# Time-mix phase: the clipping of the scan-step and distance arguments moves from the vector engine to the scalar engine

A Trainium2 kernel in raw Bass, reviewed for correctness before it was run.

## The reference

~~~python
import numpy as np
import jax
import jax.numpy as jnp
def _softmax(x, axis=-1):
    return jax.nn.softmax(x, axis=axis)
def _gelu(x):
    return jax.nn.gelu(x, approximate=True)
def _silu(x):
    return jax.nn.silu(x)
def _sigmoid(x):
    return jax.nn.sigmoid(x)
def _layernorm(x, axis=-1, eps=1e-05):
    m = jnp.mean(x, axis=axis, keepdims=True)
    v = jnp.var(x, axis=axis, keepdims=True)
    return (x - m) / jnp.sqrt(v + eps)
def _scatter_add(tgt, idx, src, axis=0):
    return tgt.at[idx].add(src)
def _segment_sum(src, seg, n):
    return jax.ops.segment_sum(src, seg, n)
kernel_name = 'mk_sandwich_d2_jaxref_r8_994ced'
def setup_inputs(seed: int=0):
    np.random.seed(seed)
    _w = jnp.asarray
    def _L0_attn_setup():
        import jax, jax.numpy as jnp
        import numpy as np
        from jax import lax
        D_MODEL = 128
        B, T = (4, 256)
        LN_EPS = 1e-05
        def _ln(x, w, b):
            mu = jnp.mean(x, axis=-1, keepdims=True)
            var = jnp.mean((x - mu) ** 2, axis=-1, keepdims=True)
            return (x - mu) * lax.rsqrt(var + LN_EPS) * w + b
        def _wkv(u, k, v):
            Bb, Tt, C = k.shape
            def step(carry, kv):
                aa, bb = carry
                kk, vv = kv
                p = jnp.maximum(bb, u + kk)
                e1 = jnp.exp(bb - p)
                e2 = jnp.exp(u + kk - p)
                out = (e1 * aa + e2 * vv) / (e1 + e2)
                p2 = jnp.maximum(bb, kk)
                e1b = jnp.exp(bb - p2)
                e2b = jnp.exp(kk - p2)
                return ((e1b * aa + e2b * vv, p2 + jnp.log(e1b + e2b)), out)
            init = (jnp.zeros((Bb, C), k.dtype), jnp.zeros((Bb, C), k.dtype))
            _, outs = lax.scan(step, init, (jnp.swapaxes(k, 0, 1), jnp.swapaxes(v, 0, 1)))
            return jnp.swapaxes(outs, 0, 1)
        key = jax.random.key(seed)
        ks = jax.random.split(key, 12)
        C = D_MODEL
        s = 0.02
        return {'x': jax.random.normal(ks[0], (B, T, C), jnp.float32), 'time_decay': jax.random.normal(ks[1], (C,), jnp.float32), 'time_first': jax.random.normal(ks[2], (C,), jnp.float32) * 0.5, 'time_shift': jax.random.normal(ks[3], (1, 1, C), jnp.float32) * 0.1, 'Wk': jax.random.normal(ks[4], (C, C), jnp.float32) * s, 'Wv': jax.random.normal(ks[5], (C, C), jnp.float32) * s, 'Wr': jax.random.normal(ks[6], (C, C), jnp.float32) * s, 'Wck': jax.random.normal(ks[7], (4 * C, C), jnp.float32) * s, 'Wcv': jax.random.normal(ks[8], (C, 4 * C), jnp.float32) * s, 'Wcr': jax.random.normal(ks[9], (C, C), jnp.float32) * s, 'ln1_w': jnp.ones((C,), jnp.float32), 'ln1_b': jnp.zeros((C,), jnp.float32), 'ln2_w': jnp.ones((C,), jnp.float32), 'ln2_b': jnp.zeros((C,), jnp.float32)}
    _L0_attn_in = _L0_attn_setup()
    def _L0_ffn_setup():
        import jax, jax.numpy as jnp
        import numpy as np
        D_IN, D_HID = (128, 512)
        def _ternary(key, shape):
            return jax.random.randint(key, shape, -1, 2).astype(jnp.float32)
        def _tlin(x, w, s):
            return jnp.einsum('bsi,oi->bso', x, w) * s
        key = jax.random.key(seed)
        ks = jax.random.split(key, 12)
        inv = lambda fan: 1.0 / np.sqrt(fan).astype(np.float32)
        return {'x': jax.random.normal(ks[0], (4, 256, D_IN), dtype=jnp.float32), 'w1_w': _ternary(ks[1], (D_HID, D_IN)), 'w1_s': jax.random.uniform(ks[2], (D_HID,), dtype=jnp.float32) * inv(D_IN), 'w2_w': _ternary(ks[3], (D_HID, D_IN)), 'w2_s': jax.random.uniform(ks[4], (D_HID,), dtype=jnp.float32) * inv(D_IN), 'h1_w': _ternary(ks[5], (D_HID, D_HID)), 'h1_s': jax.random.uniform(ks[6], (D_HID,), dtype=jnp.float32) * inv(D_HID), 'h2_w': _ternary(ks[7], (D_HID, D_HID)), 'h2_s': jax.random.uniform(ks[8], (D_HID,), dtype=jnp.float32) * inv(D_HID), 'w3_w': _ternary(ks[9], (D_IN, D_HID)), 'w3_s': jax.random.uniform(ks[10], (D_IN,), dtype=jnp.float32) * inv(D_HID)}
    _L0_ffn_in = _L0_ffn_setup()
    def _L1_attn_setup():
        import jax, jax.numpy as jnp
        import numpy as np
        B, S, H = (1, 256, 128)
        INTER, K, DST, DTR = (256, 4, 16, 64)
        def _ssm(dA, dBu, C):
            xs = (jnp.moveaxis(dA, 1, 0), jnp.moveaxis(dBu, 1, 0), jnp.moveaxis(C, 1, 0))
            state0 = jnp.zeros(dA.shape[:1] + dA.shape[2:], dA.dtype)
            def step(state, inp):
                Ai, dBui, Ci = inp
                state = Ai * state + dBui
                y = jnp.einsum('bhd,bd->bh', state, Ci)
                return (state, y)
            _, ys = jax.lax.scan(step, state0, xs)
            return jnp.moveaxis(ys, 0, 1)
        key = jax.random.key(seed)
        ks = jax.random.split(key, 10)
        sc = 0.02
        return {'x': jax.random.normal(ks[0], (B, S, H), jnp.float32), 'W_in': jax.random.normal(ks[1], (H, 2 * INTER), jnp.float32) * sc, 'conv_w': jax.random.normal(ks[2], (K, 1, INTER), jnp.float32) * sc, 'conv_b': jax.random.normal(ks[3], (INTER,), jnp.float32) * sc, 'W_x': jax.random.normal(ks[4], (INTER, DTR + 2 * DST), jnp.float32) * sc, 'W_dt': jax.random.normal(ks[5], (DTR, INTER), jnp.float32) * sc, 'b_dt': jax.random.normal(ks[6], (INTER,), jnp.float32) * sc, 'A_log': jax.random.normal(ks[7], (INTER, DST), jnp.float32) * sc, 'D': jax.random.normal(ks[8], (INTER,), jnp.float32) * sc, 'W_out': jax.random.normal(ks[9], (INTER, H), jnp.float32) * sc}
    _L1_attn_in = _L1_attn_setup()
    def _L1_ffn_setup():
        import jax, jax.numpy as jnp
        import numpy as np
        HIDDEN = 128
        FFN = 512
        NUM_EXPERTS = 8
        TOP_K = 2
        BATCH, SEQ = (2, 256)
        key = jax.random.key(seed)
        ks = jax.random.split(key, 6)
        s_h = 1.0 / np.sqrt(HIDDEN)
        s_f = 1.0 / np.sqrt(FFN)
        return {'hidden_states': jax.random.normal(ks[0], (BATCH, SEQ, HIDDEN), jnp.float32), 'gate_w': jax.random.uniform(ks[1], (HIDDEN, NUM_EXPERTS), jnp.float32, -s_h, s_h), 'gate_b': jax.random.uniform(ks[2], (NUM_EXPERTS,), jnp.float32, -s_h, s_h), 'w1': jax.random.uniform(ks[3], (NUM_EXPERTS, HIDDEN, FFN), jnp.float32, -s_h, s_h), 'w3': jax.random.uniform(ks[4], (NUM_EXPERTS, HIDDEN, FFN), jnp.float32, -s_h, s_h), 'w2': jax.random.uniform(ks[5], (NUM_EXPERTS, FFN, HIDDEN), jnp.float32, -s_f, s_f)}
    _L1_ffn_in = _L1_ffn_setup()
    _d = {'L0_attn_x': _L0_attn_in['x'], 'L0_attn_time_decay': _L0_attn_in['time_decay'], 'L0_attn_time_first': _L0_attn_in['time_first'], 'L0_attn_time_shift': _L0_attn_in['time_shift'], 'L0_attn_Wk': _L0_attn_in['Wk'], 'L0_attn_Wv': _L0_attn_in['Wv'], 'L0_attn_Wr': _L0_attn_in['Wr'], 'L0_attn_Wck': _L0_attn_in['Wck'], 'L0_attn_Wcv': _L0_attn_in['Wcv'], 'L0_attn_Wcr': _L0_attn_in['Wcr'], 'L0_attn_ln1_w': _L0_attn_in['ln1_w'], 'L0_attn_ln1_b': _L0_attn_in['ln1_b'], 'L0_attn_ln2_w': _L0_attn_in['ln2_w'], 'L0_attn_ln2_b': _L0_attn_in['ln2_b'], 'L0_ffn_w1_w': _L0_ffn_in['w1_w'], 'L0_ffn_w1_s': _L0_ffn_in['w1_s'], 'L0_ffn_w2_w': _L0_ffn_in['w2_w'], 'L0_ffn_w2_s': _L0_ffn_in['w2_s'], 'L0_ffn_h1_w': _L0_ffn_in['h1_w'], 'L0_ffn_h1_s': _L0_ffn_in['h1_s'], 'L0_ffn_h2_w': _L0_ffn_in['h2_w'], 'L0_ffn_h2_s': _L0_ffn_in['h2_s'], 'L0_ffn_w3_w': _L0_ffn_in['w3_w'], 'L0_ffn_w3_s': _L0_ffn_in['w3_s'], 'L1_attn_W_in': _L1_attn_in['W_in'], 'L1_attn_conv_w': _L1_attn_in['conv_w'], 'L1_attn_conv_b': _L1_attn_in['conv_b'], 'L1_attn_W_x': _L1_attn_in['W_x'], 'L1_attn_W_dt': _L1_attn_in['W_dt'], 'L1_attn_b_dt': _L1_attn_in['b_dt'], 'L1_attn_A_log': _L1_attn_in['A_log'], 'L1_attn_D': _L1_attn_in['D'], 'L1_attn_W_out': _L1_attn_in['W_out'], 'L1_ffn_gate_w': _L1_ffn_in['gate_w'], 'L1_ffn_gate_b': _L1_ffn_in['gate_b'], 'L1_ffn_w1': _L1_ffn_in['w1'], 'L1_ffn_w3': _L1_ffn_in['w3'], 'L1_ffn_w2': _L1_ffn_in['w2']}
    _x0 = _d['L0_attn_x']
    _d['L0_attn_x'] = jax.random.normal(jax.random.fold_in(jax.random.key(seed), 1), (2, 2048, 128), dtype=_x0.dtype)
    del _x0
    return _d
def reference(L0_attn_x, L0_attn_time_decay, L0_attn_time_first, L0_attn_time_shift, L0_attn_Wk, L0_attn_Wv, L0_attn_Wr, L0_attn_Wck, L0_attn_Wcv, L0_attn_Wcr, L0_attn_ln1_w, L0_attn_ln1_b, L0_attn_ln2_w, L0_attn_ln2_b, L0_ffn_w1_w, L0_ffn_w1_s, L0_ffn_w2_w, L0_ffn_w2_s, L0_ffn_h1_w, L0_ffn_h1_s, L0_ffn_h2_w, L0_ffn_h2_s, L0_ffn_w3_w, L0_ffn_w3_s, L1_attn_W_in, L1_attn_conv_w, L1_attn_conv_b, L1_attn_W_x, L1_attn_W_dt, L1_attn_b_dt, L1_attn_A_log, L1_attn_D, L1_attn_W_out, L1_ffn_gate_w, L1_ffn_gate_b, L1_ffn_w1, L1_ffn_w3, L1_ffn_w2):
    def _L0_attn_ref(x, time_decay, time_first, time_shift, Wk, Wv, Wr, Wck, Wcv, Wcr, ln1_w, ln1_b, ln2_w, ln2_b):
        import jax, jax.numpy as jnp
        import numpy as np
        from jax import lax
        D_MODEL = 128
        B, T = (4, 256)
        LN_EPS = 1e-05
        def _ln(x, w, b):
            mu = jnp.mean(x, axis=-1, keepdims=True)
            var = jnp.mean((x - mu) ** 2, axis=-1, keepdims=True)
            return (x - mu) * lax.rsqrt(var + LN_EPS) * w + b
        def _wkv(u, k, v):
            Bb, Tt, C = k.shape
            def step(carry, kv):
                aa, bb = carry
                kk, vv = kv
                p = jnp.maximum(bb, u + kk)
                e1 = jnp.exp(bb - p)
                e2 = jnp.exp(u + kk - p)
                out = (e1 * aa + e2 * vv) / (e1 + e2)
                p2 = jnp.maximum(bb, kk)
                e1b = jnp.exp(bb - p2)
                e2b = jnp.exp(kk - p2)
                return ((e1b * aa + e2b * vv, p2 + jnp.log(e1b + e2b)), out)
            init = (jnp.zeros((Bb, C), k.dtype), jnp.zeros((Bb, C), k.dtype))
            _, outs = lax.scan(step, init, (jnp.swapaxes(k, 0, 1), jnp.swapaxes(v, 0, 1)))
            return jnp.swapaxes(outs, 0, 1)
        Bb, Tt, C = x.shape
        ts = time_shift
        h = _ln(x, ln1_w, ln1_b)
        x_shifted = jnp.concatenate([jnp.broadcast_to(ts, (Bb, 1, C)), h[:, :-1, :]], axis=1)
        xxx = h + (h - x_shifted) * ts
        k = jnp.einsum('btc,oc->bto', xxx, Wk)
        v = jnp.einsum('btc,oc->bto', xxx, Wv)
        r = jax.nn.sigmoid(jnp.einsum('btc,oc->bto', xxx, Wr))
        wkv = _wkv(time_first, k, v)
        x = x + r * wkv
        h2 = _ln(x, ln2_w, ln2_b)
        xx2 = jnp.concatenate([h2[:, -1:, :], h2[:, :-1, :]], axis=1)
        xxx2 = h2 + (xx2 - h2) * ts
        kc = jnp.einsum('btc,oc->bto', xxx2, Wck)
        rc = jax.nn.sigmoid(jnp.einsum('btc,oc->bto', xxx2, Wcr))
        vv = jnp.einsum('bth,ch->btc', jax.nn.relu(kc) ** 2, Wcv)
        return x + rc * vv
    def _L0_ffn_ref(x, w1_w, w1_s, w2_w, w2_s, h1_w, h1_s, h2_w, h2_s, w3_w, w3_s):
        import jax, jax.numpy as jnp
        import numpy as np
        D_IN, D_HID = (128, 512)
        def _ternary(key, shape):
            return jax.random.randint(key, shape, -1, 2).astype(jnp.float32)
        def _tlin(x, w, s):
            return jnp.einsum('bsi,oi->bso', x, w) * s
        h = jax.nn.silu(_tlin(x, w1_w, w1_s)) * _tlin(x, w2_w, w2_s)
        h = jax.nn.gelu(_tlin(h, h1_w, h1_s), approximate=False)
        h = jax.nn.gelu(_tlin(h, h2_w, h2_s), approximate=False)
        return _tlin(h, w3_w, w3_s)
    def _L1_attn_ref(x, W_in, conv_w, conv_b, W_x, W_dt, b_dt, A_log, D, W_out):
        import jax, jax.numpy as jnp
        import numpy as np
        B, S, H = (1, 256, 128)
        INTER, K, DST, DTR = (256, 4, 16, 64)
        def _ssm(dA, dBu, C):
            xs = (jnp.moveaxis(dA, 1, 0), jnp.moveaxis(dBu, 1, 0), jnp.moveaxis(C, 1, 0))
            state0 = jnp.zeros(dA.shape[:1] + dA.shape[2:], dA.dtype)
            def step(state, inp):
                Ai, dBui, Ci = inp
                state = Ai * state + dBui
                y = jnp.einsum('bhd,bd->bh', state, Ci)
                return (state, y)
            _, ys = jax.lax.scan(step, state0, xs)
            return jnp.moveaxis(ys, 0, 1)
        proj = x @ W_in
        raw, gate = jnp.split(proj, 2, axis=-1)
        conv = jax.lax.conv_general_dilated(raw, conv_w, window_strides=(1,), padding=[(K - 1, 0)], dimension_numbers=('NWC', 'WIO', 'NWC'), feature_group_count=INTER)
        h = jax.nn.silu(conv + conv_b)
        ssm_p = h @ W_x
        ts, Bmat, C = jnp.split(ssm_p, [DTR, DTR + DST], axis=-1)
        dt = jax.nn.softplus(ts @ W_dt + b_dt)
        A = -jnp.exp(A_log)
        dA = jnp.exp(dt[..., None] * A)
        dBu = dt[..., None] * Bmat[:, :, None, :] * h[..., None]
        y = _ssm(dA, dBu, C)
        y = y + h * D
        y = y * jax.nn.silu(gate)
        return y @ W_out
    def _L1_ffn_ref(hidden_states, gate_w, gate_b, w1, w3, w2):
        import jax, jax.numpy as jnp
        import numpy as np
        HIDDEN = 128
        FFN = 512
        NUM_EXPERTS = 8
        TOP_K = 2
        BATCH, SEQ = (2, 256)
        B, S, D = hidden_states.shape
        T = B * S
        x = hidden_states.reshape(T, D)
        logits = x @ gate_w + gate_b
        probs = jax.nn.softmax(logits.astype(jnp.float32), axis=-1)
        top_w, top_idx = jax.lax.top_k(probs, TOP_K)
        top_w = top_w / jnp.sum(top_w, axis=-1, keepdims=True)
        combine = jnp.zeros((T, NUM_EXPERTS), jnp.float32)
        combine = combine.at[jnp.arange(T)[:, None], top_idx].set(top_w)
        combine = combine.astype(x.dtype)
        h = jax.nn.silu(jnp.einsum('td,edf->tef', x, w1)) * jnp.einsum('td,edf->tef', x, w3)
        out_e = jnp.einsum('tef,efd->ted', h, w2)
        out = jnp.einsum('ted,te->td', out_e, combine)
        return out.reshape(B, S, D)
    x = L0_attn_x
    x = x + _layernorm(_L0_attn_ref(_layernorm(x, axis=-1), L0_attn_time_decay, L0_attn_time_first, L0_attn_time_shift, L0_attn_Wk, L0_attn_Wv, L0_attn_Wr, L0_attn_Wck, L0_attn_Wcv, L0_attn_Wcr, L0_attn_ln1_w, L0_attn_ln1_b, L0_attn_ln2_w, L0_attn_ln2_b), axis=-1)
    x = x + _layernorm(_L0_ffn_ref(_layernorm(x, axis=-1), L0_ffn_w1_w, L0_ffn_w1_s, L0_ffn_w2_w, L0_ffn_w2_s, L0_ffn_h1_w, L0_ffn_h1_s, L0_ffn_h2_w, L0_ffn_h2_s, L0_ffn_w3_w, L0_ffn_w3_s), axis=-1)
    x = x + _layernorm(_L1_attn_ref(_layernorm(x, axis=-1), L1_attn_W_in, L1_attn_conv_w, L1_attn_conv_b, L1_attn_W_x, L1_attn_W_dt, L1_attn_b_dt, L1_attn_A_log, L1_attn_D, L1_attn_W_out), axis=-1)
    x = x + _layernorm(_L1_ffn_ref(_layernorm(x, axis=-1), L1_ffn_gate_w, L1_ffn_gate_b, L1_ffn_w1, L1_ffn_w3, L1_ffn_w2), axis=-1)
    return x
_drawn_inputs = setup_inputs
def setup_inputs(seed=0):
    import zlib
    import numpy as np
    out = dict(_drawn_inputs(seed))
    spreads = {'L0_attn_ln1_w': (1.0, 0.2),
     'L0_attn_ln1_b': (0.0, 0.1),
     'L0_attn_ln2_w': (1.0, 0.6),
     'L0_attn_ln2_b': (0.0, 0.529)}
    factors = {'L0_attn_time_first': 7.533,
     'L0_attn_Wcr': 5.275,
     'L1_attn_W_in': 4.553,
     'L1_attn_conv_w': 6.357,
     'L1_attn_conv_b': 4.697,
     'L1_attn_W_x': 8.0,
     'L1_attn_W_dt': 8.0,
     'L1_attn_b_dt': 8.0,
     'L1_attn_A_log': 8.0,
     'L1_attn_D': 4.685,
     'L1_attn_W_out': 5.554}
    for name, (base, spread) in spreads.items():
        noise = np.random.default_rng([zlib.crc32(name.encode()), seed]).standard_normal(out[name].shape)
        drawn = base * np.exp(spread * noise) if base else spread * noise
        out[name] = jnp.asarray(drawn.astype(out[name].dtype))
    for name, factor in factors.items():
        out[name] = (out[name] * factor).astype(out[name].dtype)
    return out
~~~

## The kernel before

This version passed the check below.

Parts that the change does not touch are left out, as marked.

~~~python
from contextlib import ExitStack, contextmanager
import concourse.bass as bass
from concourse import mybir
F32 = mybir.dt.float32
BF16 = mybir.dt.bfloat16
F16 = mybir.dt.float16
ALU = mybir.AluOpType
ACT = mybir.ActivationFunctionType
AX = mybir.AxisListType
P = 128
B = 2
T = 2048
N = 512
NT = T // N
FFN = 512
FC = FFN // P
INTER = 256
CB = INTER // P
DST = 16
DTR = 64
TAPS = 4
E = 8
EPS = 1e-5
WS = 64.0
PIECES = E + E // 2
VECS = {}
NV = 0
# ... lines 28 to 34 left out
def build(nc, xT, vecs, att_w, cv_w, tern_w, hid_w, w3_w, ssm_w, dt_w, moe_w13, moe_w2, gate_w, consts, selectors, iota_c, outT,
          last_phase=4):
    ctx = ExitStack()
    with ctx:
        def sb(name, shape, dt=F32, scope=ctx):
            return scope.enter_context(nc.sbuf_tensor(name, shape, dt))
        def sem(name):
            return ctx.enter_context(nc.semaphore(name))
        X = sb("X", [P, B, T])
# ... lines 44 to 63 left out
        with ExitStack() as mem12:
            XA = sb("XA", [P, B, T], scope=mem12)
# ... lines 66 to 71 left out
            G = Shared()
# ... lines 73 to 100 left out
def finish(nc, ctx, src, outT):
    done = ctx.enter_context(nc.semaphore("out_done"))
    with nc.Block() as block:
        @block.sync
        def _(sp):
            sp.dma_start(outT, src[:, :, :]).then_inc(done, 16)
            sp.wait_ge(done, 16)
class Shared:
    pass
@contextmanager
def semaphores_of_phase(nc, prefix, names):
    sems = {n: nc.alloc_semaphore(name=prefix + n) for n in names}
# ... lines 113 to 115 left out
def phase_time_mix(nc, G):
    vec, X, XA, G2, col, ds = G.vec, G.X, G.XA, G.G2, G.col, G.ds
    mem = ExitStack()
    with mem:
        def sb(name, shape, dt=F32):
            return mem.enter_context(nc.sbuf_tensor(name, shape, dt))
# ... lines 122 to 127 left out
        run = sb("run1", [P, B, 4, N + 1])
        xx = sb("xx1", [P, B, N])
        arg = sb("arg1", [P, B, 2, N])
        fac = sb("fac1", [P, B, 2, N])
        lns = sb("lns1", [P, B, N])
        dd = sb("dd1", [P, B, N])
        wv = sb("wv1", [P, B, N])
        rs = sb("rs1", [P, 2, B, N])
# ... lines 136 to 138 left out
        C = [mem.enter_context(nc.psum_tensor(f"pC1_{b}", [P, N], F32)) for b in range(B)]
        V = [mem.enter_context(nc.psum_tensor(f"pV1_{b}", [P, N], F32)) for b in range(B)]
        K = [mem.enter_context(nc.psum_tensor(f"pK1_{b}", [P, N], F32)) for b in range(B)]
        R = [mem.enter_context(nc.psum_tensor(f"pR1_{b}", [P, N], F32)) for b in range(B)]
        names = ("carry_init centred squared variance logs rstd xn ln1 tsg mixed keys gates_in values maxima steps argA argB "
                 "factors sums logsum dist argC argD decays vweight gate bv numer diff blend shift gated added "
                 "centred2 squared2 variance2 log2 rstd2 scaled2 carried carried_sums").split()
        S = mem.enter_context(semaphores_of_phase(nc, "tm_", names))
# ... lines 147 to 166 left out
        def _(pe):
# ... lines 168 to 183 left out
            def keys(t):
                for b in range(B):
                    pe.wait_ge(S["mixed"], at(t, b))
                    if t >= 1:
                        pe.wait_ge(S["steps"], at(t - 1, b))
                    nc.tensor.matmul(K[b][:], G.attw[:, 0, :], mix[:, b, :], start=True, stop=True).then_inc(S["keys"], 1)
            def gates(t):
# ... lines 191 to 207 left out
            def ln2_centre(t):
                for b in range(B):
                    pe.wait_ge(S["added"], at(t, b))
                    pe.wait_ge(S["ln1"], at(min(t + 2, NT - 1), b))
                    if t >= NT - 1:
                        pe.wait_ge(S["scaled2"], at(t - 1, b))
# ... lines 214 to 248 left out
        def _(act):
# ... lines 250 to 253 left out
                    act.wait_ge(S["centred"], at(t, b))
                    if t >= 3:
                        act.wait_ge(S["variance2"], at(t - 3, b))
                    nc.scalar.activation(sq[:, b, :], C[b][:], ACT.Square).then_inc(S["squared"], 1)
            def inverse_roots(t):
                for b in range(B):
                    bank = variance_bank(t, b)
                    act.wait_ge(S["variance"], at(t, b))
                    nc.scalar.activation(lnv[:, b, 0:N], bank[:], ACT.Ln, bias=G.eps_c).then_inc(S["logs"], 1)
                    nc.scalar.activation(lnv[:, b, N:2 * N], bank[:], ACT.Ln, bias=G.eps2_c,
                                         scale=1.0 + EPS).then_inc(S["logs"], 1)
                    act.wait_ge(S["logs"], 2 * at(t, b))
                    if t >= 1:
                        act.wait_ge(S["ln1"], at(t - 1, b))
                    if t >= 3:
                        act.wait_ge(S["scaled2"], at(t - 3, b))
                    nc.scalar.activation(rstd[:, b, :], lnv[:, b, :], ACT.Exp, scale=-0.5).then_inc(S["rstd"], 1)
            def ln2_square(t):
                for b in range(B):
                    act.wait_ge(S["centred2"], at(t, b))
                    nc.scalar.activation(sq[:, b, :], C[b][:], ACT.Square).then_inc(S["squared2"], 1)
            def ln2_inverse_root(t):
                for b in range(B):
                    act.wait_ge(S["variance2"], at(t, b))
                    nc.scalar.activation(lnv[:, b, 0:N], R[b][:], ACT.Ln, bias=G.eps_c).then_inc(S["log2"], 1)
                    act.wait_ge(S["log2"], at(t, b))
                    act.wait_ge(S["ln1"], at(min(t + 2, NT - 1), b))
                    if t >= NT - 1:
                        act.wait_ge(S["scaled2"], at(t - 1, b))
                    nc.scalar.activation(rstd[:, b, 0:N], lnv[:, b, 0:N], ACT.Exp, scale=-0.5).then_inc(S["rstd2"], 1)
            def exponentials(t, ready, done):
                for b in range(B):
                    act.wait_ge(ready, at(t, b))
                    nc.scalar.activation(fac[:, b, :, :], arg[:, b, :, :], ACT.Exp).then_inc(done, 1)
            def log_of_sums(t):
                for b in range(B):
                    act.wait_ge(S["sums"], at(t, b))
                    nc.scalar.activation(lns[:, b, :], run[:, b, 2, 0:N], ACT.Ln).then_inc(S["logsum"], 1)
            def value_weights(t):
                for b in range(B):
                    act.wait_ge(S["dist"], at(t, b))
                    if t >= 1:
                        act.wait_ge(S["blend"], at(t - 1, b))
                    nc.scalar.activation(wv[:, b, :], dd[:, b, :], ACT.Sigmoid, scale=-1.0,
                                         bias=col("time_first")).then_inc(S["vweight"], 1)
            def gate(t):
                for b in range(B):
                    act.wait_ge(S["gates_in"], at(t, b))
                    if t >= 2:
                        act.wait_ge(S["gated"], at(t - 2, b))
                    nc.scalar.activation(rs[:, t % 2, b, :], R[b][:], ACT.Sigmoid).then_inc(S["gate"], 1)
            square(0)
            inverse_roots(0)
            square(1)
            inverse_roots(1)
            gate(0)
            act.preload_act_table_set("natural_log_exp_and_others")
            for t in range(NT):
                exponentials(t, S["argB"], S["factors"])
                log_of_sums(t)
                if t >= 1:
                    ln2_square(t - 1)
                exponentials(t, S["argD"], S["decays"])
                if t >= 1:
                    ln2_inverse_root(t - 1)
                value_weights(t)
                if t + 1 < NT:
                    gate(t + 1)
                act.preload_act_table_set("natural_log_exp_and_others")
                if t + 2 < NT:
                    square(t + 2)
                    inverse_roots(t + 2)
            ln2_square(NT - 1)
            ln2_inverse_root(NT - 1)
        @block.gpsimd
        def _(pool):
            for t in range(NT):
                for b in range(B):
                    pool.wait_ge(S["shift"], at(t, b))
                    pool.wait_ge(S["gate"], at(t, b))
                    nc.gpsimd.tensor_tensor(o[:, b, :], o[:, b, :], rs[:, t % 2, b, :], ALU.mult).then_inc(S["gated"], 1)
                    pool.wait_ge(S["gated"], at(t, b))
                    nc.gpsimd.tensor_tensor(XA[:, b, ds(t)], o[:, b, :], xn[:, t % 2, b, :], ALU.add)\
                      .then_inc(S["added"], 1)
        @block.vector
        def _(dve):
            nc.vector.memset(G.eps_c, EPS)
            nc.vector.memset(G.eps2_c, EPS * EPS)
            nc.vector.memset(zeros[:], 0.0)
            dve.wait_ge(G.att_loaded, 48)
            nc.vector.tensor_scalar(G.one_p_ts, col("time_shift"), 1.0, None, ALU.add)
            nc.vector.tensor_scalar(G.one_m_ts, col("time_shift"), -1.0, 1.0, ALU.mult, ALU.add)
            nc.vector.tensor_tensor(G.ts_m_b, col("time_shift"), col("ln1_b"), ALU.subtract).then_inc(S["carry_init"], 1)
# ... lines 347 to 358 left out
                    dve.wait_ge(S["rstd"], at(t, b))
                    if t >= 2:
                        dve.wait_ge(S["added"], at(t - 2, b))
                    nc.vector.tensor_tensor(xn[:, t % 2, b, :], C[b][:], rstd[:, b, 0:N], ALU.mult).then_inc(S["xn"], 1)
                    if t >= 1:
                        dve.wait_ge(S["carried"], t)
                    nc.vector.scalar_tensor_tensor(out=run[:, b, 0, 1:N + 1], in0=C[b][:], scalar=col("ln1_w"),
                                                   in1=rstd[:, b, N:2 * N], op0=ALU.mult,
                                                   op1=ALU.mult).then_inc(S["ln1"], 1)
            def shift_and_mix(t):
                for b in range(B):
                    dve.wait_ge(S["ln1"], at(t, b))
                    nc.vector.tensor_scalar(tsg[:, b, :], run[:, b, 0, 0:N], col("time_shift"), col("ln1_b"),
                                            ALU.mult, ALU.subtract).then_inc(S["tsg"], 1)
                for b in range(B):
                    dve.wait_ge(S["tsg"], at(t, b))
                    if t >= 1:
                        dve.wait_ge(S["values"], at(t - 1, b))
                        dve.wait_ge(S["gates_in"], at(t - 1, b))
                    nc.vector.scalar_tensor_tensor(out=mix[:, b, :], in0=run[:, b, 0, 1:N + 1], scalar=G.one_p_ts,
                                                   in1=tsg[:, b, :], op0=ALU.mult,
                                                   op1=ALU.subtract).then_inc(S["mixed"], 1)
            def maxima(t):
                for b in range(B):
                    dve.wait_ge(S["keys"], at(t, b))
                    nc.vector.tensor_tensor_scan(run[:, b, 1, 1:N + 1], K[b][:], zeros[:], run[:, b, 1, 0:1],
                                                 ALU.max, ALU.max).then_inc(S["maxima"], 1)
            def steps(t):
                for b in range(B):
                    dve.wait_ge(S["maxima"], at(t, b))
                    nc.vector.tensor_tensor(xx[:, b, :], K[b][:], run[:, b, 1, 0:N], ALU.subtract).then_inc(S["steps"], 1)
                dve.wait_ge(S["mixed"], at(t, B - 1))
                dve.wait_ge(S["steps"], at(t, B - 1))
                nc.vector.tensor_copy(run[:, :, 0:2, 0:1], run[:, :, 0:2, N:N + 1]).then_inc(S["carried"], 1)
            def clip_steps(t):
                for b in range(B):
                    dve.wait_ge(S["steps"], at(t, b))
                    if t >= 1:
                        dve.wait_ge(S["decays"], at(t - 1, b))
                    nc.vector.tensor_scalar(arg[:, b, 0, :], xx[:, b, :], 0.0, -1.0, ALU.max, ALU.mult)\
                      .then_inc(S["argA"], 1)
                    nc.vector.tensor_scalar(arg[:, b, 1, :], xx[:, b, :], 0.0, None, ALU.min).then_inc(S["argB"], 1)
            def sums(t):
                for b in range(B):
                    dve.wait_ge(S["factors"], at(t, b))
                    if t >= 1:
                        dve.wait_ge(S["carried_sums"], t)
                    nc.vector.tensor_tensor_scan(run[:, b, 2, 1:N + 1], fac[:, b, 0, :], fac[:, b, 1, :],
                                                 run[:, b, 2, 0:1], ALU.mult, ALU.add).then_inc(S["sums"], 1)
            def distances(t):
                for b in range(B):
                    dve.wait_ge(S["logsum"], at(t, b))
                    if t >= 1:
                        dve.wait_ge(S["vweight"], at(t - 1, b))
                    nc.vector.tensor_tensor(dd[:, b, :], lns[:, b, :], xx[:, b, :], ALU.subtract).then_inc(S["dist"], 1)
                for b in range(B):
                    dve.wait_ge(S["dist"], at(t, b))
                    nc.vector.tensor_scalar(arg[:, b, 0, :], dd[:, b, :], 0.0, None, ALU.min).then_inc(S["argC"], 1)
                    nc.vector.tensor_scalar(arg[:, b, 1, :], dd[:, b, :], 0.0, -1.0, ALU.max, ALU.mult)\
                      .then_inc(S["argD"], 1)
            def weigh_values(t):
                for b in range(B):
                    dve.wait_ge(S["decays"], at(t, b))
                    dve.wait_ge(S["values"], at(t, b))
                    nc.vector.tensor_tensor(bv[:, b, :], V[b][:], fac[:, b, 1, :], ALU.mult).then_inc(S["bv"], 1)
            def numerators(t):
                for b in range(B):
                    dve.wait_ge(S["bv"], at(t, b))
                    nc.vector.tensor_tensor_scan(run[:, b, 3, 1:N + 1], fac[:, b, 0, :], bv[:, b, :],
                                                 run[:, b, 3, 0:1], ALU.mult, ALU.add).then_inc(S["numer"], 1)
            def blend(t):
                for b in range(B):
                    dve.wait_ge(S["numer"], at(t, b))
                    if t >= 1:
                        dve.wait_ge(S["added"], at(t - 1, b))
                    nc.vector.tensor_tensor(o[:, b, :], V[b][:], run[:, b, 3, 0:N], ALU.subtract).then_inc(S["diff"], 1)
                for b in range(B):
                    dve.wait_ge(S["diff"], at(t, b))
                    dve.wait_ge(S["vweight"], at(t, b))
                    nc.vector.tensor_tensor(o[:, b, :], o[:, b, :], wv[:, b, :], ALU.mult).then_inc(S["blend"], 1)
                for b in range(B):
                    dve.wait_ge(S["blend"], at(t, b))
                    nc.vector.tensor_tensor(o[:, b, :], o[:, b, :], run[:, b, 3, 0:N], ALU.add).then_inc(S["shift"], 1)
                dve.wait_ge(S["shift"], at(t, B - 1))
                nc.vector.tensor_copy(run[:, :, 2:4, 0:1], run[:, :, 2:4, N:N + 1]).then_inc(S["carried_sums"], 1)
            def ln2_scale(t):
                for b in range(B):
                    dve.wait_ge(S["rstd2"], at(t, b))
                    nc.vector.scalar_tensor_tensor(out=G2[:, b, ds(t, 1)], in0=C[b][:], scalar=col("ln2_w"),
                                                   in1=rstd[:, b, 0:N], op0=ALU.mult, op1=ALU.mult)\
                      .then_inc(S["scaled2"], 1)
            normalise(0)
            shift_and_mix(0)
            maxima(0)
            steps(0)
            for t in range(NT):
                clip_steps(t)
                if t + 1 < NT:
                    normalise(t + 1)
                sums(t)
                if t + 1 < NT:
                    shift_and_mix(t + 1)
                distances(t)
                if t + 1 < NT:
                    maxima(t + 1)
                weigh_values(t)
                if t + 1 < NT:
                    steps(t + 1)
                numerators(t)
                if t >= 1:
                    ln2_scale(t - 1)
                blend(t)
            ln2_scale(NT - 1)
            dve.wait_ge(S["scaled2"], NT * B)
            for b in range(B):
                nc.vector.tensor_copy(G2[:, b, 0:1], G2[:, b, T:T + 1])
def phase_ffn(nc, G):
    vec, X, XA, G2, col, ds = G.vec, G.X, G.XA, G.G2, G.col, G.ds
    mem = ExitStack()
    KS, HS, G1S, G2S = 4.0, 16.0, 64.0, 256.0
    with mem:
        def sb(name, shape, dt=F32):
            return mem.enter_context(nc.sbuf_tensor(name, shape, dt))
        scaled = sb("scaled2", [P, B, N])
        mix = sb("mix2", [P, B, N])
        tsg = mix
        relu = sb("relu2", [P, 2, N])
# ... lines 486 to 509 left out
        M = [mem.enter_context(nc.psum_tensor(f"pM2_{b}", [P, N], F32)) for b in range(B)]
        Y = [mem.enter_context(nc.psum_tensor(f"pY2_{b}", [P, N], F32)) for b in range(B)]
        R = [mem.enter_context(nc.psum_tensor(f"pR2_{i}", [P, N], F32)) for i in range(4)]
# ... lines 513 to 516 left out
        ATT, CV, TERN, HID, ALL = 1, 2, 3, 4, 5
# ... lines 518 to 523 left out
        S = mem.enter_context(semaphores_of_phase(nc, "ffn_", names))
# ... lines 525 to 530 left out
        def _(pe):
# ... lines 532 to 546 left out
            def body(t, first):
# ... lines 548 to 592 left out
                pe.wait_ge(S["w_low"], ALL)
                for layer, hi, lo, done, ready in ((0, A_hi, A_lo, S["gelu1"], S["hidden_low"]),
                                                   (1, B_hi, B_lo, S["gelu2"], S["gelu1_low"])):
                    up = (S["up1"], S["up2"])[layer]
                    for b in range(B):
                        for o in range(FC):
                            i = b * FC + o
                            if i >= FC:
                                pe.wait_ge(done, t * (B * FC) + (i - FC + 1))
                            elif layer == 0:
                                pe.wait_ge(S["hidden"], nth(t, B - 1, FC - 1))
                            else:
                                pe.wait_ge(S["gelu1"], nth(t, B - 1, o))
                            for k in range(FC):
                                if o == 0:
                                    pe.wait_ge(ready, nth(t, b, k))
                                last = product(R[o][:], hid_hi[:, layer, k, o * P:(o + 1) * P],
                                               hid_lo[:, layer, k, o * P:(o + 1) * P], hi[:, b, k, :], lo[:, b, k, :],
# ... lines 611 to 623 left out
        def _(act):
            def square(b, src, done, ready, count, scale=1.0):
                act.wait_ge(ready, count)
                nc.scalar.activation(sq[:, b, :], src[:], ACT.Square, scale=scale).then_inc(done, 1)
            def inverse_root(b, src, variance, log, done, count):
                act.wait_ge(variance, count)
                nc.scalar.activation(lnv[:, b, :], src[:], ACT.Ln, bias=G.eps_c).then_inc(log, 1)
                act.wait_ge(log, count)
                nc.scalar.activation(rstd[:, b, :], lnv[:, b, :], ACT.Exp, scale=-0.5).then_inc(done, 1)
            act.wait_ge(G.ffn_loaded, 64)
            for i, (w, hi, lo) in enumerate(weights):
# ... lines 635 to 646 left out
            def body(t, first):
                if not first:
                    square_before(t)
                for b in range(B):
                    if b and not first:
                        finish_before(t)
                    for f in range(FC):
                        i = b * FC + f
                        act.wait_ge(S["keys"], nth(t, b, f))
                        if i >= 2:
                            act.wait_ge(S["squares"], t * (B * FC) + (i - 1))
                        nc.scalar.activation(relu[:, i % 2, :], R[f][:], ACT.Relu, scale=KS / (WS * WS))\
                          .then_inc(S["relus"], 1)
                for b in range(B):
# ... lines 661 to 671 left out
                for b in range(B):
                    for f in range(FC):
# ... lines 674 to 677 left out
                        nc.scalar.activation(silu[:, i % 2, :], R[2 * (i % 2)][:], ACT.Silu,
                                             scale=col("w1_s", f)).then_inc(S["silus"], 1)
                for scales, up, done, low_before, low in (
                        ("h1_s", S["up1"], S["gelu1"], S["hidden_low"], S["gelu1_low"]),
                        ("h2_s", S["up2"], S["gelu2"], S["gelu1_low"], S["gelu2_low"])):
                    for b in range(B):
                        for o in range(FC):
                            act.wait_ge(up, nth(t, b, o))
                            act.wait_ge(low if b else low_before, nth(t, b - 1 if b else B - 1, o))
                            nc.scalar.activation(stage[:, o, :], R[o][:], ACT.Gelu, scale=col(scales, o))\
                              .then_inc(done, 1)
            body(0, True)
            with act.Fori(1, NT) as t:
# ... lines 691 to 713 left out
        def _(dve):
            dve.wait_ge(G.ffn_loaded, 64)
            nc.vector.tensor_scalar(G.w3w[:, :], G.w3w[:, :], col("w3_s"), None, ALU.mult).then_inc(S["scaled_w3"], 1)
            for name, factor in (("w1_s", 1 / WS), ("w2_s", HS / WS), ("h1_s", 1 / (WS * HS)), ("h2_s", 1 / (WS * G1S))):
                first = VECS[name]
                last = nc.vector.tensor_scalar(vec[:, first:first + FC], vec[:, first:first + FC], factor, None, ALU.mult)
            last.then_inc(S["scales"], 1)
            for i, (w, hi, lo) in enumerate(weights):
# ... lines 722 to 728 left out
            dve.wait_ge(S["scales"], 1)
            def scale(b, src, ready, done, count, dst, factor=1.0):
                dve.wait_ge(ready, count)
                nc.vector.scalar_tensor_tensor(out=dst, in0=src[:], scalar=factor, in1=rstd[:, b, :],
                                               op0=ALU.mult, op1=ALU.mult).then_inc(done, 1)
            def add_residual(t, b, scaled_, added, count):
                dve.wait_ge(scaled_, count)
                nc.vector.tensor_tensor(X[:, b, ds(t)], X[:, b, ds(t)], scaled[:, b, :], ALU.add).then_inc(added, 1)
            def high_part(t, i, staged, hi, high, factor=1.0):
                b, f = i // FC, i % FC
                dve.wait_ge(staged, nth(t, b, f))
                nc.vector.tensor_scalar(hi[:, b, f, :], stage[:, f, :], factor, None, ALU.mult).then_inc(high, 1)
            def low_part(t, i, high, hi, lo, low, factor):
                b, f = i // FC, i % FC
# ... lines 743 to 833 left out
def phase_ssm(nc, G):
    vec, X, col, ds = G.vec, G.X, G.col, G.ds
    mem = ExitStack()
    BC = 2 * DST
    LAG = 3
    RING = 4
    with mem:
        def sb(name, shape, dt=F32):
            return mem.enter_context(nc.sbuf_tensor(name, shape, dt))
# ... lines 843 to 866 left out
        YB = [mem.enter_context(nc.psum_tensor(f"pY3_{c}", [P, N], F32)) for c in range(CB)]
        DD = mem.enter_context(nc.psum_tensor("pD3", [P, 3, N], F32))
        CC = mem.enter_context(nc.psum_tensor("pC3", [P, N], F32))
        Q = [mem.enter_context(nc.psum_tensor(f"pQ3_{i}", [P, N], F32)) for i in range(2)]
# ... lines 871 to 874 left out
        S = mem.enter_context(semaphores_of_phase(nc, "ssm_", names))
# ... lines 876 to 906 left out
        def _(pe):
# ... lines 908 to 988 left out
            PE_PREP, PE_TAIL = (0, 1, 2, 3, 4, 5, 6, 7, 8, 9), (11, 13)
# ... lines 990 to 1017 left out
        def _(act):
            def inverse_root(variance, log, done, t, b):
                act.wait_ge(variance, at(t, b))
                nc.scalar.activation(lnv[:, b, :], Q[1][:], ACT.Ln, bias=G.eps_c).then_inc(log, 1)
                act.wait_ge(log, at(t, b))
                nc.scalar.activation(rstd[:, b, :], lnv[:, b, :], ACT.Exp, scale=-0.5).then_inc(done, 1)
            def prep(t, b, step):
                if step == 0:
# ... lines 1026 to 1048 left out
                elif step == 6:
                    for c in range(CB):
                        act.wait_ge(S["dt_in"], chunk(t, b, c))
                        wait_past(act, S["dBu"], state(t, b, 0) - 1 - DST)
                        nc.scalar.activation(dtu[:, b, c, :], Q[c][:], ACT.Abs, bias=col("b_dt", c))\
                          .then_inc(S["magnitude"], 1)
                        nc.scalar.activation(dt[:, b, c, :], Q[c][:], ACT.Relu, bias=col("b_dt", c))\
                          .then_inc(S["relu"], 1)
                elif step == 7:
                    act.wait_ge(S["magnitude"], chunk(t, b, CB - 1))
                    nc.scalar.activation(dtu[:, b, :, :], dtu[:, b, :, :], ACT.Exp, scale=-1.0).then_inc(S["expm"], 1)
                elif step == 8:
                    act.wait_ge(S["expm"], at(t, b))
# ... lines 1062 to 1069 left out
            def decay(t, b, n):
                wait_past(act, S["scan"], slot_before(t, b, n))
                for c in range(CB):
                    last = nc.scalar.activation(dA[:, slot(b, n), c, :], dt[:, b, c, :], ACT.Exp,
                                                scale=negA[:, c, n:n + 1])
                last.then_inc(S["dA"], 1)
# ... lines 1076 to 1096 left out
            ACT_PREP, ACT_TAIL = (0, 1, 4, 5, 6, 8, 9, 10, 11), (12, 13)
            act.preload_act_table_set("natural_log_exp_and_others")
            nc.scalar.activation(negA[:, :, :].rearrange("p c n -> p (c n)"),
                                 vec[:, VECS["A_log"]:VECS["A_log"] + CB * DST], ACT.Exp).then_inc(S["logA"], 1)
            act.wait_ge(S["carry0"], 3)
            act.wait_ge(S["turned"], 1)
# ... lines 1103 to 1171 left out
        def _(dve):
# ... lines 1173 to 1229 left out
            DVE_PREP, DVE_TAIL = (1, 8, 9, 10), (2, 14)
            nc.vector.memset(carry[:], 0.0).then_inc(S["carry0"], 1)
            nc.vector.memset(xn[:, :, 0:TAPS - 1], 0.0).then_inc(S["carry0"], 1)
            dve.wait_ge(S["logA"], 1)
            nc.vector.tensor_scalar(negA[:, :, :], negA[:, :, :], -1.0, None, ALU.mult).then_inc(S["carry0"], 1)
            dve.wait_ge(S["carry0"], 3)
            dve.wait_ge(G.ssm_loaded, 48)
            for c in range(CB):
                for k in range(TAPS):
                    last = nc.vector.tensor_scalar(diag[:, c, k, :], G.ident, col("conv_w", k * CB + c), None, ALU.mult)
            last.then_inc(S["diag"], 1)
            nc.vector.tensor_reduce(wsum[:, :], G.wout, AX.X, ALU.add).then_inc(S["wsum"], 1)
            dve.wait_ge(S["wsum"], 1)
            nc.vector.tensor_scalar(wsum[:, :], wsum[:, :], 1.0 / P, None, ALU.mult).then_inc(S["wmean"], 1)
            dve.wait_ge(S["wmean"], 1)
            for c in range(CB):
                last = nc.vector.tensor_scalar(G.wout[:, c, :], G.wout[:, c, :], wsum[:, c:c + 1], None, ALU.subtract)
            last.then_inc(S["wcentred"], 1)
            for step in range(4):
# ... lines 1249 to 1252 left out
def phase_moe(nc, G):
    vec, X, ds = G.vec, G.X, G.ds
    mem = ExitStack()
    TC = N // P
    GROUPS = NT * B
    CHUNKS = GROUPS * TC
    PAIRS = 2 * CHUNKS
    ROWS = 2 * P
    TILES = (PAIRS * P + E * (ROWS - 1)) // ROWS
    COLS = 2 * TILES
    UNITS = 2 * TILES
    PARTS = 8
    PP = PAIRS // PARTS
    GRID = B * T // ROWS
    AHEAD, GR, HR, YR = 6, 8, 4, 4
    LAG = 3
    BIG = 1e30
    with mem:
        def sb(name, shape, dt=F32):
            return mem.enter_context(nc.sbuf_tensor(name, shape, dt))
        I32, U32 = mybir.dt.int32, mybir.dt.uint32
        rows = nc.dram_tensor("moe_rows", (P * CHUNKS, 2 * P), F16, kind="Internal").ap()
        outs = nc.dram_tensor("moe_outs", (P * (PAIRS + COLS), P), F32, kind="Internal").ap()
# ... lines 1276 to 1342 left out
        total = hid[:, :, :].rearrange("p r (j d) -> p r j d", j=TC)
        sums = sb("sums4", [P, CHUNKS])
        minus = sb("minus4", [P, CHUNKS])
        var = sb("var4", [P, CHUNKS])
        scale = sb("scale4", [P, CHUNKS])
        R1 = mem.enter_context(nc.psum_tensor("pR1_4", [P, 2, N], F32))
        R3 = mem.enter_context(nc.psum_tensor("pR3_4", [P, 2, N], F32))
        XG = mem.enter_context(nc.psum_tensor("pX4", [P, 2, N], F32))
        Y = mem.enter_context(nc.psum_tensor("pY4", [P, 2, N], F32))
# ... lines 1352 to 1363 left out
        S = mem.enter_context(semaphores_of_phase(nc, "moe_", names))
# ... lines 1365 to 1514 left out
        def _(act):
# ... lines 1516 to 1520 left out
            def inverse_root(i):
# ... lines 1522 to 1524 left out
                if i >= 2:
                    act.wait_ge(S["normed"], i - 1)
                nc.scalar.activation(rstd[:, i % 2, :], lnv[:, i % 2, :], ACT.Exp, scale=-0.5).then_inc(S["rstd"], 1)
            def high(i):
                act.wait_ge(S["normed"], i + 1)
# ... lines 1530 to 1548 left out
            act.wait_ge(S["gap"], 1)
            nc.scalar.activation(ratio[:, :], gap[:, :], ACT.Exp).then_inc(S["ratio"], 1)
            act.wait_ge(S["ratio"], 1)
            nc.scalar.activation(logs2[:, :], ratio[:, :], ACT.Ln, bias=1.0).then_inc(S["logs2"], 1)
            act.wait_ge(S["logs2"], 1)
            nc.scalar.activation(share[:, :], logs2[:, :], ACT.Exp, scale=-1.0).then_inc(S["share"], 1)
            for q in range(PARTS):
                k = slice(q * PP, (q + 1) * PP)
# ... lines 1557 to 1591 left out
            def inverse_spread(i):
# ... lines 1593 to 1595 left out
                act.wait_ge(S["logC"], i + 1)
                nc.scalar.activation(var[:, slab(i)], var[:, slab(i)], ACT.Exp, scale=-0.5).then_inc(S["rstdC"], 1)
            for i in range(GROUPS + 1):
                if i < GROUPS:
# ... lines 1600 to 1603 left out
        def _(pool):
# ... lines 1605 to 1619 left out
            def gather(i):
                if i >= GR:
                    pool.wait_ge(S["x_turned"], i - GR + 1)
                for r in range(2):
                    nc.gpsimd.indirect_dma_start(
                        g[:, i % GR, r, :], None, rows,
                        bass.IndirectOffsetOnAxis(ap=source[:, 2 * i + r:2 * i + r + 1], axis=0))\
                      .then_inc(S[f"gathered{i % GR}"], 16)
# ... lines 1628 to 1633 left out
            for i in range(TILES):
# ... lines 1635 to 1637 left out
                for r in range(2):
                    nc.gpsimd.indirect_dma_start(
                        outs, bass.IndirectOffsetOnAxis(ap=to[:, 2 * i + r:2 * i + r + 1], axis=0),
                        y[:, i % YR, r, :], None).then_inc(S[f"scattered{i % YR}"], 16)
            for i in range(GROUPS):
                pool.wait_ge(S["scale"], i + 1)
# ... lines 1644 to 1651 left out
        def _(dve):
# ... lines 1653 to 1666 left out
            dve.wait_ge(S["consts"], 1)
            nc.vector.tensor_scalar(part_f[:, :], part_f[:, :], 1.0, None, ALU.add).then_inc(S["lanes_in"], 1)
            def normalise(i):
                dve.wait_ge(S["rstd"], i + 1)
# ... lines 1671 to 1694 left out
            dve.wait_ge(S["logits"], 1)
            nc.vector.tensor_reduce(best[:, 0, :], last_expert(logits[:, :, :]), AX.X, ALU.max).then_inc(S["best1"], 1)
            dve.wait_ge(S["best1"], 1)
            nc.vector.tensor_tensor(equal[:, :, :], logits[:, :, :], over_experts(best[:, 0, :]), ALU.is_equal)\
# ... lines 1699 to 1701 left out
            dve.wait_ge(S["code1"], 1)
            nc.vector.tensor_reduce(first[:, :], last_expert(equal[:, :, :]), AX.X, ALU.max).then_inc(S["first1"], 1)
            dve.wait_ge(S["first1"], 1)
            nc.vector.tensor_tensor(picks[:, 0, :, :], rev_all, over_experts(first[:, :]), ALU.is_equal)\
# ... lines 1706 to 1709 left out
            dve.wait_ge(S["masked"], 1)
            nc.vector.tensor_reduce(best[:, 1, :], last_expert(logits[:, :, :]), AX.X, ALU.max).then_inc(S["best2"], 1)
            dve.wait_ge(S["best2"], 1)
            nc.vector.tensor_tensor(gap[:, :], best[:, 1, :], best[:, 0, :], ALU.subtract).then_inc(S["gap"], 1)
# ... lines 1714 to 1717 left out
            dve.wait_ge(S["code2"], 1)
            nc.vector.tensor_reduce(first[:, :], last_expert(equal[:, :, :]), AX.X, ALU.max).then_inc(S["first2"], 1)
            dve.wait_ge(S["first2"], 1)
            nc.vector.tensor_tensor(picks[:, 1, :, :], rev_all, over_experts(first[:, :]), ALU.is_equal)\
# ... lines 1722 to 1730 left out
            dve.wait_ge(S["counted"], 1)
            steps = lane_f[:, 0:GRID].unsqueeze(1).to_broadcast([P, E, GRID])
            nc.vector.scalar_tensor_tensor(out=grid[:, :, :], in0=steps, scalar=float(ROWS),
                                           in1=counts.unsqueeze(2).to_broadcast([P, E, GRID]),
# ... lines 1735 to 1758 left out
            dve.wait_ge(S["pos_i"], 1)
            nc.vector.tensor_scalar(col_i[:, :], pos_i[:, :], 7, None, ALU.logical_shift_right).then_inc(S["col_i"], 1)
            dve.wait_ge(S["col_i"], 1)
            nc.vector.tensor_copy(col_h[:, :], col_i[:, :]).then_inc(S["col_h"], 1)
# ... lines 1763 to 1779 left out
            dve.wait_ge(S["expert_f"], 1)
            nc.vector.tensor_scalar(expert[:, :], expert_f[:, :], float(E - 1), None, ALU.min).then_inc(S["expert"], 1)
            dve.wait_ge(S["listed"], 1)
            by_part, by_pair = listed[:, 0:COLS], listed[:, COLS:2 * COLS]
# ... lines 1784 to 1793 left out
            dve.wait_ge(S["from_f"], 2)
            nc.vector.tensor_scalar(source[:, :], from_f[:, :], 0.0, None, ALU.max).then_inc(S["source"], 1)
            nc.vector.scalar_tensor_tensor(out=empty[:, :], in0=by_part, scalar=0.0, in1=spare_f[:, :],
                                           op0=ALU.is_equal, op1=ALU.mult).then_inc(S["empty"], 1)
# ... lines 1798 to 1865 left out
def kernel(**inputs):
# ... lines 1867 to 1910 left out
    for name, value in arrays.items():
        arrays[name] = value = np.ascontiguousarray(value)
        args[name] = nc.dram_tensor(name, value.shape, mybir.dt.from_np(value.dtype), kind="ExternalInput").ap()
    outT = nc.dram_tensor("outT", (P, B, T), F32, kind="ExternalOutput").ap()
# ... lines 1915 to 1918 left out
~~~

## The change

The vector engine carries most of the time-mix recurrence, so the four clipping instructions per tile and batch that feed the exponentials are moved to the scalar engine. Each argument becomes a Relu of `xx` or `dd`, with scale 1 or -1, and the following Exp uses `scale=-1.0` to restore the sign. `clip_steps` and the second half of `distances` disappear. New `factors` and `decays` functions on the scalar engine carry waits that now protect `arg`, `fac`, `xx` and `dd`, and `steps` on the vector engine gains one on `argB`.

~~~diff
--- before.py
+++ after.py
@@ -280,12 +280,29 @@
                     act.wait_ge(S["ln1"], at(min(t + 2, NT - 1), b))
                     if t >= NT - 1:
                         act.wait_ge(S["scaled2"], at(t - 1, b))
                     nc.scalar.activation(rstd[:, b, 0:N], lnv[:, b, 0:N], ACT.Exp, scale=-0.5).then_inc(S["rstd2"], 1)
-            def exponentials(t, ready, done):
-                for b in range(B):
-                    act.wait_ge(ready, at(t, b))
-                    nc.scalar.activation(fac[:, b, :, :], arg[:, b, :, :], ACT.Exp).then_inc(done, 1)
+            def factors(t):
+                for b in range(B):
+                    act.wait_ge(S["steps"], at(t, b))
+                    if t >= 1:
+                        act.wait_ge(S["decays"], at(t - 1, b))
+                    nc.scalar.activation(arg[:, b, 0, :], xx[:, b, :], ACT.Relu).then_inc(S["argA"], 1)
+                    nc.scalar.activation(arg[:, b, 1, :], xx[:, b, :], ACT.Relu, scale=-1.0).then_inc(S["argB"], 1)
+                for b in range(B):
+                    act.wait_ge(S["argB"], at(t, b))
+                    if t >= 1:
+                        act.wait_ge(S["numer"], at(t - 1, b))
+                    nc.scalar.activation(fac[:, b, :, :], arg[:, b, :, :], ACT.Exp, scale=-1.0).then_inc(S["factors"], 1)
+            def decays(t):
+                for b in range(B):
+                    act.wait_ge(S["dist"], at(t, b))
+                    act.wait_ge(S["factors"], at(t, b))
+                    nc.scalar.activation(arg[:, b, 0, :], dd[:, b, :], ACT.Relu, scale=-1.0).then_inc(S["argC"], 1)
+                    nc.scalar.activation(arg[:, b, 1, :], dd[:, b, :], ACT.Relu).then_inc(S["argD"], 1)
+                    act.wait_ge(S["argD"], at(t, b))
+                    act.wait_ge(S["sums"], at(t, b))
+                    nc.scalar.activation(fac[:, b, :, :], arg[:, b, :, :], ACT.Exp, scale=-1.0).then_inc(S["decays"], 1)
             def log_of_sums(t):
                 for b in range(B):
                     act.wait_ge(S["sums"], at(t, b))
                     nc.scalar.activation(lns[:, b, :], run[:, b, 2, 0:N], ACT.Ln).then_inc(S["logsum"], 1)
@@ -308,13 +325,13 @@
             inverse_roots(1)
             gate(0)
             act.preload_act_table_set("natural_log_exp_and_others")
             for t in range(NT):
-                exponentials(t, S["argB"], S["factors"])
+                factors(t)
                 log_of_sums(t)
                 if t >= 1:
                     ln2_square(t - 1)
-                exponentials(t, S["argD"], S["decays"])
+                decays(t)
                 if t >= 1:
                     ln2_inverse_root(t - 1)
                 value_weights(t)
                 if t + 1 < NT:
@@ -385,20 +402,14 @@
                                                  ALU.max, ALU.max).then_inc(S["maxima"], 1)
             def steps(t):
                 for b in range(B):
                     dve.wait_ge(S["maxima"], at(t, b))
+                    if t >= 1:
+                        dve.wait_ge(S["argB"], at(t - 1, b))
                     nc.vector.tensor_tensor(xx[:, b, :], K[b][:], run[:, b, 1, 0:N], ALU.subtract).then_inc(S["steps"], 1)
                 dve.wait_ge(S["mixed"], at(t, B - 1))
                 dve.wait_ge(S["steps"], at(t, B - 1))
                 nc.vector.tensor_copy(run[:, :, 0:2, 0:1], run[:, :, 0:2, N:N + 1]).then_inc(S["carried"], 1)
-            def clip_steps(t):
-                for b in range(B):
-                    dve.wait_ge(S["steps"], at(t, b))
-                    if t >= 1:
-                        dve.wait_ge(S["decays"], at(t - 1, b))
-                    nc.vector.tensor_scalar(arg[:, b, 0, :], xx[:, b, :], 0.0, -1.0, ALU.max, ALU.mult)\
-                      .then_inc(S["argA"], 1)
-                    nc.vector.tensor_scalar(arg[:, b, 1, :], xx[:, b, :], 0.0, None, ALU.min).then_inc(S["argB"], 1)
             def sums(t):
                 for b in range(B):
                     dve.wait_ge(S["factors"], at(t, b))
                     if t >= 1:
@@ -410,13 +421,8 @@
                     dve.wait_ge(S["logsum"], at(t, b))
                     if t >= 1:
                         dve.wait_ge(S["vweight"], at(t - 1, b))
                     nc.vector.tensor_tensor(dd[:, b, :], lns[:, b, :], xx[:, b, :], ALU.subtract).then_inc(S["dist"], 1)
-                for b in range(B):
-                    dve.wait_ge(S["dist"], at(t, b))
-                    nc.vector.tensor_scalar(arg[:, b, 0, :], dd[:, b, :], 0.0, None, ALU.min).then_inc(S["argC"], 1)
-                    nc.vector.tensor_scalar(arg[:, b, 1, :], dd[:, b, :], 0.0, -1.0, ALU.max, ALU.mult)\
-                      .then_inc(S["argD"], 1)
             def weigh_values(t):
                 for b in range(B):
                     dve.wait_ge(S["decays"], at(t, b))
                     dve.wait_ge(S["values"], at(t, b))
@@ -451,9 +457,8 @@
             shift_and_mix(0)
             maxima(0)
             steps(0)
             for t in range(NT):
-                clip_steps(t)
                 if t + 1 < NT:
                     normalise(t + 1)
                 sums(t)
                 if t + 1 < NT:
~~~

## The check

The check is the build for the chip, then a run in the instruction-level simulator with its race detector on. The run must end, and the outputs must be finite and agree with the reference within bounds. The ways it can end:

A. it passes
B. a data race: two accesses to the same memory (SBUF, PSUM or DRAM) that nothing orders, a PSUM bank conflict among them
C. a semaphore race: a wait that different increments can meet, or an increment or clear that is not ordered with a wait and can change what the wait sees
D. deadlock or hang: instructions wait on each other for ever, whether the build finds the cycle, the simulator stops, or the run times out
E. NaN or inf turns up in an output or on the way
F. wrong values: finite, but they differ from the reference by more than the check allows
G. a read of memory that was never written or still holds another tile's data, or an access out of bounds
H. the build refuses the kernel: no space, an operand or instruction that the hardware rules do not allow, or a check of the builder such as low-precision accumulation
I. the chip stops the program with an error

## The review, before the run

The review takes `at(t, b)` as the running count after tile t, batch b. Each of `argA` to `argD`, `factors` and `decays` still gets one increment per (t, b).

**Algebra.** The old pair was `-max(x,0)` and `min(x,0)`, followed by Exp. The new pair is `relu(x)` and `relu(-x)`, followed by Exp with scale -1, which gives the same values. For `dd` the old slots were `min(dd,0)` and `-max(dd,0)`. The new slots are `relu(-dd)` and `relu(dd)`, so slot order is kept. Arguments to Exp stay at or below 0.

**`xx`.** DVE `steps` writes it. The two Relus in `factors` and DVE `distances` read it.
- The read is ordered by `act.wait_ge(S["steps"], at(t, b))`.
- For reuse, `steps(t+1)` waits `S["argB"]` at (t, b). argB follows argA on one in-order engine, so both reads are done.
- `distances(t)` no longer waits for its own `dist`. `weigh_values(t)` waits `decays`, which ACT raises only after waiting `dist`, and it precedes `steps(t+1)`.

**`arg`.** It is now written and read by ACT only.
- Exp in `factors` waits `argB`, and Exp in `decays` waits `argD`. These are the same-engine read-after-write waits.
- The older code also waited only on the second of the two semaphores and relied on in-order completion. `decay` in the SSM phase does the same on ACT with `last.then_inc`.
- Overwrites are covered: `decays` waits `factors` at (t, b), and `factors(t)` waits `decays` at (t-1, b).

**`fac`.** This is the place that deserves the least trust, because its protection used to come from DVE program order through `clip_steps`.
- `factors(t)` overwrites what `weigh_values(t-1)` and `numerators(t-1)` read. It waits `S["numer"]` at (t-1, b). `numerators` itself waits `bv`, so both readers are finished.
- `decays(t)` overwrites what `sums(t)` reads, and it waits `S["sums"]` at (t, b).

**`dd`.** `distances(t)` waits `vweight` at (t-1, b). `value_weights(t-1)` follows `decays(t-1)` on ACT, so the new Relu reads are finished. The write-after-write on `dd` is closed through the same chain.

**`lns` and `run[:, :, 2]`.**
- `log_of_sums(t)` waits `sums(t)`, which follows `distances(t-1)` on DVE.
- `sums(t+1)` waits `factors(t+1)`, which follows `log_of_sums(t)` on ACT.

**Lost ordering.** ACT's first wait of a trip used to imply that all of `blend(t-1)` was complete. Now it implies only `numerators(t-1)`. Before `log_of_sums` waits `sums(t)`, ACT writes only `arg` and `fac`. That wait restores the full ordering, since `sums(t)` follows `blend(t-1)`. The old `clip_steps` wait on `decays` repeated what `weigh_values` had already waited for.

**Deadlock.**
- `factors(t)` needs `steps(t)` and `numer(t-1)`. DVE issues both in trip t-1, and they depend on `decays(t-1)`, which ACT has already passed.
- `steps(t+1)` needs `argB(t)`, which ACT produces before `factors(t)`. `sums(t)`, earlier in DVE order, already requires that.
- `dist` precedes the old `argD`.
- At t = 0 the waits on earlier tiles are guarded, and for t = NT-1 no `steps(NT)` is issued. No cycle forms.

**Semaphores.** argA to argD now have ACT as their only incrementer in the visible code. Each sees 8 increments over 4 tiles and 2 batches. The largest wait is 8 (`argB`, `argD`), or 6 in `steps`.

**PSUM.** No new access. ACT reads only SBUF in the new code. `K` is still read by DVE and released through `steps`.

**Build.** Relu without bias, Relu with a scale and Exp with `scale=-1.0` all appear elsewhere in this kernel. Relu is already used in the SSM phase under the `natural_log_exp_and_others` preload. The Trainium skill's "ScalarE: Activation LUTs" page lists Relu as filler in every set. No allocation changes.

**Remaining doubt.** Omitted PE code might wait on an arg semaphore for its old DVE meaning. Nothing visible suggests that it does.

Chances: A 93%, B 3%, C 1%, D 1%, E 0.3%, F 0.7%, G 0.3%, H 0.6%, I 0.1%.

Forecast: A.

## The result

The version passed the check.

## An earlier try

An earlier version of this change failed with a data race:

~~~text
RaceCondition: Single-core race (core 0)
WRITE(fac1) without proper synchronization with prior op READ(fac1) which is DVE instruction #48, but this WRITE is only synchronized with DVE instructions through #46.
Prior Instruction I-660 : DVE TensorScalarPtr wait:S[tm_bv]>=1 out=[dt.float32@run1_set+1540:[[4104, 128], [1, 512]]] in=[dt.float32@fac1_set:[[2048, 128], [1, 512]], dt.float32@run1_set+1539:[[4104, 128], [1, 1]], dt.float32@bv1_set:[[1024, 128], [1, 512]]] op0=AluOpType.mult reverse0=False op1=AluOpType.add reverse1=False apply_transpose=False is_tensor_scalar_addr=False is_scalar_tensor_tensor=True is_tensor_tensor_scan=True negate_second_output=False  update:S[tm_numer]++1
Current Instruction I-332 : ACT Activation wait:S[tm_argB]>=3 out=[dt.float32@fac1_set:[[2048, 128], [1, 1024]]] in=[dt.float32@arg1_set:[[2048, 128], [1, 1024]], 0, -1, 0] func=ActivationFunctionType.Exp  update:S[tm_factors]++1
~~~

From that version to this one:

~~~diff
--- before.py
+++ after.py
@@ -284,18 +284,20 @@
             def factors(t):
                 for b in range(B):
                     act.wait_ge(S["steps"], at(t, b))
                     if t >= 1:
                         act.wait_ge(S["decays"], at(t - 1, b))
                     nc.scalar.activation(arg[:, b, 0, :], xx[:, b, :], ACT.Relu).then_inc(S["argA"], 1)
                     nc.scalar.activation(arg[:, b, 1, :], xx[:, b, :], ACT.Relu, scale=-1.0).then_inc(S["argB"], 1)
                 for b in range(B):
                     act.wait_ge(S["argB"], at(t, b))
+                    if t >= 1:
+                        act.wait_ge(S["numer"], at(t - 1, b))
                     nc.scalar.activation(fac[:, b, :, :], arg[:, b, :, :], ACT.Exp, scale=-1.0).then_inc(S["factors"], 1)
             def decays(t):
                 for b in range(B):
                     act.wait_ge(S["dist"], at(t, b))
                     act.wait_ge(S["factors"], at(t, b))
                     nc.scalar.activation(arg[:, b, 0, :], dd[:, b, :], ACT.Relu, scale=-1.0).then_inc(S["argC"], 1)
                     nc.scalar.activation(arg[:, b, 1, :], dd[:, b, :], ACT.Relu).then_inc(S["argD"], 1)
                     act.wait_ge(S["argD"], at(t, b))
                     act.wait_ge(S["sums"], at(t, b))
~~~

## Which parts matter

Each of these was run through the same check:

- the change without its part at lines 393 to 400 (from `def clip_steps(t):`) of the kernel before: passed the check

## Why

The risk is lost ordering. The old `clip_steps(t)` ran on DVE after everything in `blend(t-1)`, so ACT's old wait on `argB` implied that all DVE work of the previous trip was finished. Once ACT clips the arguments itself, the ordering of each buffer has to be established again.

**`fac`: the write-after-read edge that no other wait supplies.** `factors(t)` overwrites `fac[:, b, :, :]`, whose last reader is the scan in `numerators(t-1)`. In DVE order, trip t-1 runs `weigh_values(t-1)`, then `steps(t)`, then `numerators(t-1)`.

Waiting on `S["steps"]` at (t, b) therefore covers the multiply in `weigh_values` but not the scan. Waiting on `decays` at (t-1, b) does not cover the scan either, because the scan runs after those Exps and reads what they wrote. The line that closes it is `act.wait_ge(S["numer"], at(t - 1, b))`.

The earlier try lacked exactly that wait and failed. Its report names a scan that waits `S[tm_bv]>=1`, which is tile 0, batch 0. The racing Exp waits `S[tm_argB]>=3`, which is tile 1, batch 0.

The instruction numbers fit as well. `steps(1)` issues two subtractions and one copy, and then the first scan of `numerators(0)` follows. If the scan is #48, the copy is #47 and the second subtraction is #46. The report says the write is synchronised through #46, which is the last `steps` increment that ACT waited for.

**`fac` within a trip.** `decays(t)` overwrites what `sums(t)` reads. `act.wait_ge(S["sums"], at(t, b))` orders it. `log_of_sums(t)`, earlier on ACT, already waits for the same counts.

**`xx`.** DVE `steps(t+1)` overwrites what the two Relus of `factors(t)` read. `dve.wait_ge(S["argB"], at(t - 1, b))`, evaluated for the later tile, orders it. `sums(t)`, earlier on DVE, also waits `factors` at (t, b), and each of those Exps waited for its `argB`. By reading, the explicit wait repeats an order already present; its removal was not run.

**`arg` and `dd`.**
- `arg` is now private to ACT. The Exps wait `argB` and `argD` for their inputs. Overwrites wait `decays` of the tile before or `factors` of the same tile.
- `dd` is read after `act.wait_ge(S["dist"], at(t, b))`. Its rewrite is held by `vweight` at (t-1, b), which ACT raises after the Relus of `decays(t-1)`.

**No cycle from the new wait.** In ACT order, `decays(t-1)` precedes `factors(t)`. In DVE order, `weigh_values(t-1)` waits for those decays, and `numerators(t-1)` comes later in the same trip. Neither waits for `factors(t)`, so ACT's wait on `numer` can be met. The first DVE consumer of `factors(t)` is `sums(t)`, in the next trip.

**Values.** exp(-relu(x)) and exp(-relu(-x)) equal the old exp(-max(x,0)) and exp(min(x,0)). For `dd` the roles of the slots are swapped, and so are the scales (`scale=-1.0` first), so slot 0 still holds exp(min(dd,0)).

**The run with a part left out.** Keeping the definition at lines 393 to 400 passed. The call `clip_steps(t)` is removed by a different hunk, so the kept function is never called. That run shows the deletion is inert and nothing more.

**Not settled.** The evidence isolates only the `numer` wait. Whether the other added waits are needed was not run. The left-out PE code was judged only by the pass.

## On a chip

The pass shows ordering and values in the simulator; no chip run is shown. The Trainium skill's "ScalarE: Activation LUTs" page says a function missing from the active set writes a wrong result without a fault, and it lists relu as filler in every set, so the added Relus should need no table switch. That expectation rests on the page, not on a run.

## The review in hindsight

The forecast was right. The deciding step was picking `fac` as the least trusted place "because its protection used to come from DVE program order through `clip_steps`" and closing it with "It waits `S["numer"]` at (t-1, b)." The earlier try failed on that same pair of accesses, so the review stood on the load-bearing line.

The paragraph on lost ordering reached a right conclusion with one slip. ACT's first wait of a trip is now on `steps`, which does not imply `numerators(t-1)`; the `numer` waits before the Exps do. The slip did no harm, because the Relus issued before those waits write `arg`, which only ACT uses.

One step could have gone further. The review names the `numer` wait without saying that `steps(t)` precedes `numerators(t-1)` on DVE. That order is why the `steps` wait alone cannot protect `fac`, and it separates the `numer` wait from added waits that repeat an existing order.

## What to carry to other kernels

When an instruction moves to another engine, list everything its old place in program order implied, not only its own operands. For each buffer that a later instruction overwrites, find the last reader on every engine, the overwriting one included, and check that the overwrite is ordered after that read; check the moved instruction's own inputs and outputs in the same way. A wait on a result of the next tile does not give that order when software pipelining issues that result before the previous tile's last read, as `steps(t)` before `numerators(t-1)` here.
